# A change to a kernel

A Trainium2 kernel in Tile for eight cores. Each change is traced through the code before it is run; then its result is given, and at the end why.

## The inputs

From the reference program:

~~~python
kernel_name = 'mk_adaln_attn_ffn_d1_seqx_r8_47e517'
~~~

The reference program's inputs, by name, type and shape, before any split over the cores:

~~~text
x: bfloat16 [4, 256, 256]
fside_BxSxS_0: bfloat16 [4, 256, 256]
cond_512: bfloat16 [4, 64]
L0_cond_w: bfloat16 [256]
L0_cond_u: bfloat16 [256]
L0_attn_W_K: bfloat16 [16, 128, 256]
L0_attn_W_Q: bfloat16 [16, 128, 256]
L0_attn_W_V: bfloat16 [16, 128, 256]
L0_attn_W_O: bfloat16 [256, 2048]
L0_cond2_w: bfloat16 [256]
L0_cond2_u: bfloat16 [256]
L0_ffn_gate_w: bfloat16 [8, 256]
L0_ffn_expert_w: bfloat16 [8, 256, 256]
L0_ffn_expert_b: bfloat16 [8, 256]
~~~

## The kernel

This version passes the check below.

~~~python
import math
import concourse.bass as bass
from concourse import mybir
BF = mybir.dt.bfloat16
F32 = mybir.dt.float32
AF = mybir.ActivationFunctionType
ALU = mybir.AluOpType
AX = mybir.AxisListType
B, T, C = 4, 256, 256
E = 8
E30 = math.exp(30.0)
QSCALE = 1.0 / math.sqrt(128.0)
NEG = -1.0e10
def input_shard_spec():
    r8 = ("core_a", "core_b", "hbm")
    b4 = ("core_a", "core_b")
    return {
        "fside_BxSxS_0": (b4, None, "hbm"),
        "cond_512": (b4, None),
        "L0_cond_w": ("hbm",),
        "L0_cond_u": ("hbm",),
        "L0_cond2_w": ("hbm",),
        "L0_cond2_u": ("hbm",),
        "L0_attn_W_K": (r8, None, None),
        "L0_attn_W_Q": (r8, None, None),
        "L0_attn_W_V": (r8, None, None),
        "L0_attn_W_O": (None, r8),
    }
def kernel(tc, ins, outs):
    nc = tc.nc
    with (
        tc.sbuf_pool(name="c", bufs=1) as cp,
        tc.sbuf_pool(name="w", bufs=2) as wp,
        tc.psum_pool(name="ps", bufs=1) as pp,
    ):
        body(tc, nc, ins, outs, cp, wp, pp)
def body(tc, nc, ins, outs, cp, wp, pp):
    x, f_in = ins["x"], ins["fside_BxSxS_0"]
    out = outs[0]
    ET = mybir.EngineType
    groups = {"mm": [0, 1, 2], "s": [3, 4, 5], "pt": [6, 7]}
    turn = dict.fromkeys(groups, 0)
    def psum(tag, shape, dt):
        if tag in groups:
            g = groups[tag]
            bank = g[turn[tag] % len(g)]
            turn[tag] += 1
        else:
            bank = tag
        return pp.tile(shape, dt, name=f"bank{bank}", tag=f"bank{bank}", bufs=1)
    cond = cp.tile([128, 64], BF, name="cond")
    f_sb = cp.tile([128, 2, 128], BF, name="f_sb")
    wv_ = cp.tile([128, 4], BF, name="wv_")
    wq = cp.tile([128, 2, 256], BF, name="wq")
    wk = cp.tile([128, 2, 256], BF, name="wk")
    wv = cp.tile([128, 2, 256], BF, name="wv")
    wo = cp.tile([128, 2, 256], BF, name="wo")
    x_sb = cp.tile([128, 2, 128], BF, name="x_sb")
    ident = cp.tile([128, 128], BF, name="ident")
    cmask = cp.tile([128, 128], BF, name="cmask")
    col = lambda k: ins[k][:].rearrange("(c o) -> c o", o=1)
    engines = {ET.PE, ET.Activation, ET.DVE, ET.Pool, ET.SP}
    with tc.manual_schedule(engines=engines):
        nc.sync.dma_start(out=f_sb[:], in_=f_in[0, :, :].rearrange("(t p) c -> p t c", p=128))
        nc.gpsimd.dma_start(out=cond[:], in_=ins["cond_512"][0:1, :].to_broadcast([128, 64]))
        nc.scalar.dma_start(out=wv_[:, 0:1], in_=col("L0_cond_w"))
        nc.scalar.dma_start(out=wv_[:, 1:2], in_=col("L0_cond_u"))
        nc.scalar.preload_act_table_set("natural_log_exp_and_others")
        pid = nc.sync.partition_id()
        nc.sync.dma_start(
            out=x_sb[:],
            in_=x[bass.ds(pid // 2, 1), :, bass.ds((pid % 2) * 128, 128)].rearrange("b (t p) c -> p (b t) c", p=128),
        )
        for t, k in ((wq, "L0_attn_W_Q"), (wk, "L0_attn_W_K"), (wv, "L0_attn_W_V")):
            nc.sync.dma_start(out=t[:], in_=ins[k][:, :, :].rearrange("h p d -> p h d"))
        nc.sync.dma_start(out=wo[:], in_=ins["L0_attn_W_O"][:, :].rearrange("(t p) f -> p t f", p=128))
        nc.gpsimd.memset(ident[:], 0.0)
        nc.gpsimd.affine_select(
            out=ident[:], in_=ident[:], compare_op=ALU.not_equal, fill=1.0, base=0, pattern=[[-1, 128]], channel_multiplier=1
        )
        nc.gpsimd.dma_start(out=wv_[:, 2:3], in_=col("L0_cond2_w"))
        nc.gpsimd.dma_start(out=wv_[:, 3:4], in_=col("L0_cond2_u"))
        main(tc, nc, ins, out, cp, wp, psum, locals())
def main(tc, nc, ins, out, cp, wp, psum, L):
    x = ins["x"]
    cond, f_sb, wv_, wq, wk, wv, wo, x_sb, ident, pid, cmask = (
        L[k] for k in ("cond", "f_sb", "wv_", "wq", "wk", "wv", "wo", "x_sb", "ident", "pid", "cmask")
    )
    stack = cp.tile([128, 240], BF, name="stack")
    st16 = stack[:, 112:128]
    ones = cp.tile([1, 128], BF, name="ones")
    iota8 = cp.tile([128, 8], mybir.dt.uint32, name="iota8")
    nc.gpsimd.memset(cmask[:], 0.0)
    nc.gpsimd.affine_select(
        out=cmask[:], in_=cmask[:], compare_op=ALU.is_ge, fill=NEG, base=0, pattern=[[-1, 128]], channel_multiplier=1
    )
    nc.vector.memset(stack[:], 0.0)
    with nc.allow_low_precision("ones and zeros"):
        nc.vector.tensor_reduce(st16, ident[:].rearrange("p (r j) -> p j r", j=16), axis=AX.X, op=ALU.add)
    nc.gpsimd.memset(ones[:], 1.0)
    nc.gpsimd.iota(iota8[:], pattern=[[1, 8]], base=0, channel_multiplier=0)
    ssum = cp.tile([128, 1], F32, name="ssum")
    nc.vector.reduce_sum(ssum[:], cond[:], axis=AX.X)
    es = cp.tile([128, 1], F32, name="es")
    ew_ = cp.tile([128, 2], F32, name="ew_")
    de = cp.tile([128, 2], F32, name="de")
    dd = cp.tile([128, 2], F32, name="dd")
    fT_ps = psum("s", [128, 256], BF)
    for t in range(2):
        nc.tensor.transpose(fT_ps[:, 128 * t : 128 * t + 128], f_sb[:, t], ident[:])
    nc.scalar.activation(ew_[:, 0:1], wv_[:, 0:1], AF.Exp)
    nc.scalar.activation(es[:], ssum[:], AF.Exp, scale=-1.0)
    ek = cp.tile([128, T], F32, name="ek")
    nc.scalar.activation(ek[:], fT_ps[:], AF.Exp)
    nc.scalar.activation(de[:, 0:1], ew_[:, 0:1], AF.Exp, scale=-1.0)
    q2 = cp.tile([128, 1], F32, name="q2")
    nc.vector.tensor_scalar(q2[:], es[:], 1.0, 2.0, op0=ALU.add, op1=ALU.mult)
    tf = cp.tile([128, 1], F32, name="tf")
    nc.vector.reciprocal(tf[:], q2[:])
    ekc = cp.tile([128, T], F32, name="ekc")
    nc.vector.tensor_scalar_min(ekc[:], ek[:], E30)
    nc.vector.scalar_tensor_tensor(dd[:, 0:1], tf[:], 0.5, de[:, 0:1], op0=ALU.add, op1=ALU.mult)
    fT = cp.tile([128, T], BF, name="fT")
    nc.scalar.copy(fT[:], fT_ps[:])
    ekv = cp.tile([128, T], F32, name="ekv")
    nc.gpsimd.tensor_mul(ekv[:], ekc[:], fT[:])
    eu0 = cp.tile([128, T], F32, name="eu0")
    nc.scalar.activation(eu0[:], fT[:], AF.Exp, bias=wv_[:, 1:2])
    def scan(dst, src, i, rev):
        d = dd[:, i : i + 1].to_broadcast([128, T])
        o, s = (dst[:, ::-1], src[:, ::-1]) if rev else (dst[:, :], src[:, :])
        nc.vector.tensor_tensor_scan(o, d, s, 0.0, op0=ALU.mult, op1=ALU.add)
    df = cp.tile([128, T], BF, name="df")
    db = cp.tile([128, T], BF, name="db")
    nf = cp.tile([128, T], BF, name="nf")
    nb = cp.tile([128, T], BF, name="nb")
    cc1 = cp.tile([128, T], BF, name="cc1")
    cv1 = cp.tile([128, T], BF, name="cv1")
    scan(df, ekc, 0, False)
    xT_ps = psum("s", [128, 256], BF)
    for t in range(2):
        nc.tensor.transpose(xT_ps[:, 128 * t : 128 * t + 128], x_sb[:, t], ident[:])
    ex = cp.tile([128, T], F32, name="ex")
    nc.scalar.activation(ex[:], xT_ps[:], AF.Exp, scale=-1.0)
    ope = cp.tile([128, T], F32, name="ope")
    nc.gpsimd.tensor_scalar(ope[:], ex[:], 1.0, 1.0, op0=ALU.add, op1=ALU.mult)
    scan(db, ekc, 0, True)
    def dummies(n, tag="s"):
        ps = psum(tag, [128, 512], F32)
        for _ in range(n):
            nc.tensor.matmul(ps[:, 0:128], ident[:], ident[:], start=True, stop=True)
    def weight_T(w, swap):
        ps = psum("mm", [128, 2, 256], BF)
        for a in range(2):
            for b in range(2):
                i, j = (b, a) if swap else (a, b)
                nc.tensor.transpose(ps[:, i, 128 * j : 128 * j + 128], w[:, j, 128 * i : 128 * i + 128], ident[:])
        return ps
    def wcopy(ps, nm):
        t_ = cp.tile([128, 2, 256], BF, name=nm)
        nc.scalar.copy(t_[:], ps[:])
        return t_
    wqT = wcopy(weight_T(wq, False), "wqT")
    dummies(5)
    sc1 = cp.tile([128, 1], F32, name="sc1")
    nc.vector.tensor_scalar(sc1[:], tf[:], 0.4, 0.8, op0=ALU.mult, op1=ALU.add)
    nc.vector.scalar_tensor_tensor(cc1[:], eu0[:], E30, ekc[:], op0=ALU.min, op1=ALU.subtract)
    nc.gpsimd.tensor_mul(cv1[:], cc1[:], fT[:])
    scan(nf, ekv, 0, False)
    d_ps = psum("pt", [128, T], F32)
    for j, t_ in enumerate((df, db, cc1)):
        nc.tensor.matmul(d_ps[:], ident[:], t_[:], start=j == 0, stop=j == 2)
    nc.scalar.activation(ew_[:, 1:2], wv_[:, 2:3], AF.Exp)
    nc.scalar.activation(de[:, 1:2], ew_[:, 1:2], AF.Exp, scale=-1.0)
    eu1 = cp.tile([128, T], F32, name="eu1")
    nc.scalar.activation(eu1[:], fT[:], AF.Exp, bias=wv_[:, 3:4])
    lns = cp.tile([128, 1], F32, name="lns")
    nc.scalar.activation(lns[:], sc1[:], AF.Ln)
    nc.vector.scalar_tensor_tensor(dd[:, 1:2], tf[:], 0.5, de[:, 1:2], op0=ALU.add, op1=ALU.mult)
    dm = cp.tile([128, T], F32, name="dm")
    nc.vector.scalar_tensor_tensor(dm[:], d_ps[:], 1e-8, ope[:], op0=ALU.max, op1=ALU.mult)
    scan(nb, ekv, 0, True)
    f2 = [cp.tile([128, T], F32, name=nm) for nm in ("df2", "db2", "nf2", "nb2", "c2", "t1", "cv2", "t2", "l2", "rd2")]
    df2, db2, nf2, nb2, c2, t1, cv2, t2, l2, rd2 = f2
    nc.vector.scalar_tensor_tensor(c2[:], eu1[:], E30, ekc[:], op0=ALU.min, op1=ALU.subtract)
    ld = cp.tile([128, T], F32, name="ld")
    nc.scalar.activation(ld[:], dm[:], AF.Ln)
    rd = cp.tile([128, T], F32, name="rd")
    nc.scalar.activation(rd[:], ld[:], AF.Exp, scale=-1.0, bias=lns[:])
    wkT = wcopy(weight_T(wk, False), "wkT")
    dummies(3)
    n_ps = psum("pt", [128, T], F32)
    for j, t_ in enumerate((nf, cv1, nb)):
        nc.tensor.matmul(n_ps[:], ident[:], t_[:], start=j == 0, stop=j == 2)
    hT = []
    for g in range(2):
        t_ = cp.tile([128, 128], BF, name=f"hT{g}")
        nc.vector.tensor_mul(t_[:], n_ps[:, 128 * g : 128 * g + 128], rd[:, 128 * g : 128 * g + 128])
        hT.append(t_)
    hall = [cp.tile([128, 8, 128], BF, name=f"hall{g}") for g in range(2)]
    r2T = cp.tile([128, T], F32, name="r2T")
    r2all = cp.tile([128, 8, 32], F32, name="r2all")
    prt = cp.tile([128, 4, 2, 256], BF, name="prt")
    x2 = cp.tile([128, 256], BF, name="x2")
    xall = cp.tile([128, 8, 256], BF, name="xall")
    shared = [hall[0][:], hall[1][:], r2all[:], prt[:], xall[:]]
    with tc.collective(replica_groups=[list(range(8))], shared_outs=shared, sems=9) as cc:
        S = cc.sems
        for g in range(2):
            cc.remote_dma_broadcast_einops(hall[g][:], hT[g][:], remote_sem=S[g], repeat="R p f -> S p R f")
        wvT = wcopy(weight_T(wv, False), "wvT")
        woT = wcopy(weight_T(wo, True), "woT")
        gw = cp.tile([8, 256], BF, name="gw")
        nc.sync.dma_start(out=gw[:], in_=ins["L0_ffn_gate_w"][:, :])
        gwT = cp.tile([128, 2, 8], F32, name="gwT")
        gps = psum("mm", [128, 2, 8], BF)
        for ct in range(2):
            nc.tensor.transpose(gps[:, ct, :], gw[:, 128 * ct : 128 * ct + 128], ident[0:8, 0:8])
        nc.scalar.copy(gwT[:], gps[:])
        dummies(10)
        xr = cp.tile([128, 256], BF, name="xr")
        nc.sync.dma_start(
            out=xr[:],
            in_=x[:, :, :].rearrange("b (q r) f -> (b q) r f", r=8)[:, bass.ds(pid, 1), :].rearrange("q r f -> q (r f)"),
        )
        ebr = cp.tile([1, E * 256], BF, name="ebr")
        nc.sync.dma_start(out=ebr[:], in_=ins["L0_ffn_expert_b"][:, :].rearrange("(o e) f -> o (e f)", o=1))
        ew = cp.tile([128, E, 2, 256], BF, name="ew")
        scan(df2, ekc, 1, False)
        scan(db2, ekc, 1, True)
        scan(nf2, ekv, 1, False)
        scan(nb2, ekv, 1, True)
        nc.gpsimd.tensor_add(t1[:], c2[:], df2[:])
        nc.gpsimd.tensor_add(t1[:], t1[:], db2[:])
        for q in range(4):
            nc.gpsimd.memset(ew[0:1, 2 * q, 0, 0:1], 0.0)
        nc.gpsimd.tensor_mul(cv2[:], c2[:], fT[:])
        nc.gpsimd.tensor_add(t2[:], nf2[:], cv2[:])
        nc.gpsimd.tensor_add(t2[:], t2[:], nb2[:])
        for g in range(2):
            cc.wait_inc(S[g], 16, acquire=[hall[g][:]])
        hv = [h_[:].rearrange("p (b c) t -> p b c t", c=2) for h_ in hall]
        qT = [[None] * 2 for _ in range(2)]
        kT = [[None] * 2 for _ in range(2)]
        def proj(g, h, isq):
            w_ = wqT if isq else wkT
            ps = psum("mm", [128, 4, 128], F32)
            for dt in range(2):
                nc.tensor.matmul(ps[:], w_[:, dt, 128 * h : 128 * h + 128], hv[g][:, :, dt, :], start=dt == 0, stop=dt == 1)
            t_ = cp.tile([128, 4, 128], BF, name=f"{'q' if isq else 'k'}T{g}{h}")
            dve = (g, h, isq) in ((0, 0, False), (1, 0, True), (1, 0, False), (1, 1, False))
            if dve and isq:
                nc.vector.tensor_scalar(t_[:], ps[:], QSCALE, None, op0=ALU.mult)
            elif dve:
                nc.vector.tensor_copy(t_[:], ps[:])
            elif isq:
                nc.scalar.mul(t_[:], ps[:], QSCALE)
            else:
                nc.scalar.copy(t_[:], ps[:])
            (qT if isq else kT)[g][h] = t_
        sums0 = [cp.tile([128, 4], F32, name=f"sums0{h}") for h in range(2)]
        sums1 = [[cp.tile([128, 2], F32, name=f"sums1{h}{pr}") for pr in range(2)] for h in range(2)]
        P = [cp.tile([128, 2, 384], BF, name=f"P{b}") for b in range(B)]
        def S0mask(bank):
            s = psum(bank, [128, 4, 128], F32)
            nc.tensor.matmul(s[:], ident[:], cmask[:, None, :].to_broadcast([128, 4, 128]), start=True, stop=False)
            return s
        def S0(h, s):
            for b in range(4):
                nc.tensor.matmul(s[:, b, :], qT[0][h][:, b, :], kT[0][h][:, b, :], start=False, stop=b == 3)
            m = wp.tile([128, 4], F32, name="m0")
            nc.vector.tensor_reduce(m[:], s[:], axis=AX.X, op=ALU.max, negate=True)
            return s, m
        def E0(h, sm, bs):
            s, m = sm
            for b in bs:
                nc.scalar.activation(
                    P[b][:, h, 0:128], s[:, b, :], AF.Exp, bias=m[:, b : b + 1], accum_out=sums0[h][:, b : b + 1]
                )
        def S1(h, pr, bank):
            s = psum(bank, [128, 2, 2, 128], F32)
            for bb in range(2):
                b = 2 * pr + bb
                nc.tensor.matmul(s[:, bb, 0, :], qT[1][h][:, b, :], kT[0][h][:, b, :], start=True, stop=True)
                nc.tensor.matmul(s[:, bb, 1, :], qT[1][h][:, b, :], kT[1][h][:, b, :], start=True, stop=False)
                nc.tensor.matmul(s[:, bb, 1, :], ident[:], cmask[:], start=False, stop=True)
            m = wp.tile([128, 2], F32, name="m1", bufs=4)
            nc.vector.tensor_reduce(m[:], s[:].rearrange("p h k f -> p h (k f)"), axis=AX.X, op=ALU.max, negate=True)
            return s, m
        def E1(h, pr, sm):
            s, m = sm
            for bb in range(2):
                nc.scalar.activation(
                    P[2 * pr + bb][:, h, 128:384],
                    s[:, bb].rearrange("p k f -> p (k f)"),
                    AF.Exp,
                    bias=m[:, bb : bb + 1],
                    accum_out=sums1[h][pr][:, bb : bb + 1],
                )
        Pn = [cp.tile([128, 2, 384], BF, name=f"Pn{b}") for b in range(B)]
        rs0 = [cp.tile([128, 4], F32, name=f"rs0{h}") for h in range(2)]
        def recip0(h):
            nc.vector.reciprocal(rs0[h][:], sums0[h][:])
        def norm0(h, bs):
            rs = rs0[h]
            for b in bs:
                nc.gpsimd.tensor_scalar(
                    Pn[b][:, h, 0:128], P[b][:, h, 0:128], rs[:, b : b + 1], 1.0, op0=ALU.mult, op1=ALU.mult
                )
        rs1 = [[cp.tile([128, 2], F32, name=f"rs1{h}{pr}") for pr in range(2)] for h in range(2)]
        def recip1(h, pr):
            nc.vector.reciprocal(rs1[h][pr][:], sums1[h][pr][:])
        def norm1(h, b, dve=False):
            o, i, k = Pn[b][:, h, 128:384], P[b][:, h, 128:384], rs1[h][b // 2][:, b % 2 : b % 2 + 1]
            if dve:
                nc.vector.tensor_scalar(o, i, k, None, op0=ALU.mult)
            else:
                nc.gpsimd.tensor_scalar(o, i, k, 1.0, op0=ALU.mult, op1=ALU.mult)
        V = [None] * 4
        po_act = ()
        V_ps = [None] * 4
        def vproj(b):
            ps = psum((4, 2, 0, 1)[b], [128, 2, 256], F32)
            for tt in range(2):
                for dt in range(2):
                    nc.tensor.matmul(ps[:, tt, :], hv[tt][:, b, dt, :], wvT[:, dt, :], start=dt == 0, stop=dt == 1)
            V[b] = cp.tile([128, 2, 256], BF, name=f"V{b}")
            V_ps[b] = ps
        def vcopy(b, act):
            (nc.scalar.copy if act else nc.vector.tensor_copy)(V[b][:], V_ps[b][:])
        pts = [None] * 4
        def PTa(b):
            pts[b] = psum((5, 6, 7, 3)[b], [128, 2, 384], BF)
            for h in range(2):
                nc.tensor.transpose(pts[b][:, h, 0:128], Pn[b][:, h, 0:128], ident[:])
        def PTb(b):
            pt = pts[b]
            for h in range(2):
                for k in (1, 2):
                    nc.tensor.transpose(pt[:, h, 128 * k : 128 * k + 128], Pn[b][:, h, 128 * k : 128 * k + 128], ident[:])
            pT = wp.tile([128, 2, 384], BF, name="pT", bufs=4)
            nc.vector.tensor_copy(pT[:], pt[:])
            return pT
        def Z(b, pT):
            z = psum((4, 2, 0, 1)[b], [128, 2, 256], F32)
            for h in range(2):
                nc.tensor.matmul(z[:, h, :], V[b][:, 0, 128 * h : 128 * h + 128], pT[:, h, 0:256], start=True, stop=False)
                nc.tensor.matmul(
                    z[:, h, 128:256], V[b][:, 1, 128 * h : 128 * h + 128], pT[:, h, 256:384], start=False, stop=True
                )
            zT = wp.tile([128, 2, 256], BF, name="zT", bufs=4)
            nc.scalar.copy(
                zT[:].rearrange("p h (j s t) -> p (h j) s t", j=2, t=16), z[:].rearrange("p h (j t s) -> p (h j) s t", j=2, t=16)
            )
            return zT
        def O(b, zT):
            o = psum((5, 6, 7, 3)[b], [128, 2, 256], F32)
            for j in range(2):
                for h in range(2):
                    nc.tensor.matmul(o[:, j, :], zT[:, h, 128 * j : 128 * j + 128], woT[:, h, :], start=h == 0, stop=h == 1)
            po = wp.tile([128, 2, 256], BF, name="po", bufs=4)
            if b in po_act:
                nc.scalar.copy(po[:], o[:])
            else:
                nc.vector.tensor_copy(po[:], o[:])
            cc.remote_dma_broadcast_einops(
                prt[:, b], po[:], remote_sem=S[3 + b], rearrange="R (S p) j f -> S (R p) j f"
            )
        ys = []
        ys_of = ((0, 1), (2, 3), (4, 5), (6,), (7,))
        def ybias(q):
            es_ = ys_of[q]
            y = psum((4, 2, 0, 1, 5)[q], [128, len(es_), 256], F32)
            nc.tensor.matmul(
                y[:].rearrange("p e f -> p (e f)"),
                ones[:],
                ebr[:, 256 * es_[0] : 256 * es_[-1] + 256],
                start=True,
                stop=False,
            )
            ys.append(y)
        ma = S0mask(3)
        mb = S0mask(4)
        proj(0, 0, True)
        proj(0, 0, False)
        proj(0, 1, True)
        proj(0, 1, False)
        nc.vector.tensor_scalar_max(t1[:], t1[:], 1e-8)
        sa = S0(0, ma)
        nc.scalar.activation(l2[:], t1[:], AF.Ln, scale=2.0)
        nc.scalar.activation(rd2[:], l2[:], AF.Exp, scale=-1.0, bias=lns[:])
        nc.gpsimd.tensor_mul(
            r2T[:].rearrange("p (s j t) -> p j s t", j=2, t=16),
            t2[:].rearrange("p (j t s) -> p j s t", j=2, t=16),
            rd2[:].rearrange("p (j t s) -> p j s t", j=2, t=16),
        )
        cc.remote_dma_broadcast_einops(r2all[:], r2T[:], remote_sem=S[2], rearrange="R p (S t) -> S p R t")
        proj(1, 0, True)
        E0(0, sa, range(4))
        sb = S0(1, mb)
        proj(1, 0, False)
        for q in range(4):
            eq = slice(2 * q, 2 * q + 2)
            nc.sync.dma_start(
                out=ew[:, eq, :, :].rearrange("p e c f -> p (e c) f"),
                in_=ins["L0_ffn_expert_w"][eq, :, :].rearrange("e (c p) f -> p (e c) f", p=128),
            )
        proj(1, 1, True)
        E0(1, sb, range(4))
        proj(1, 1, False)
        recip0(0)
        norm0(0, range(4))
        sc = S1(0, 0, 5)
        E1(0, 0, sc)
        sd = S1(1, 0, 6)
        E1(1, 0, sd)
        se = S1(0, 1, 7)
        E1(0, 1, se)
        recip0(1)
        norm0(1, (0, 1))
        sf = S1(1, 1, 3)
        E1(1, 1, sf)
        vproj(0)
        vproj(1)
        recip1(0, 0)
        norm1(0, 0)
        norm1(0, 1)
        norm0(1, (2, 3))
        vcopy(0, False)
        recip1(1, 0)
        norm1(1, 0, True)
        norm1(1, 1, True)
        vcopy(1, False)
        vproj(2)
        vproj(3)
        PTa(0)
        PTa(1)
        recip1(0, 1)
        norm1(0, 2)
        norm1(0, 3)
        p0 = PTb(0)
        p1 = PTb(1)
        vcopy(2, True)
        PTa(2)
        z0 = Z(0, p0)
        PTa(3)
        z1 = Z(1, p1)
        recip1(1, 1)
        norm1(1, 2, True)
        norm1(1, 3, True)
        p2 = PTb(2)
        p3 = PTb(3)
        vcopy(3, True)
        O(0, z0)
        z2 = Z(2, p2)
        O(1, z1)
        z3 = Z(3, p3)
        O(2, z2)
        nc.scalar.preload_act_table_set("exp_and_others")
        O(3, z3)
        def busy(n):
            ps = psum(5, [128, 512], F32)
            for _ in range(n):
                nc.tensor.matmul(ps[:], ident[:], wqT[:].rearrange("p a f -> p (a f)"), start=True, stop=True)
        h2hi = cp.tile([128, 2, 128], BF, name="h2hi")
        h2f = cp.tile([128, 2, 128], F32, name="h2f")
        cc.wait_inc(S[2], 16, acquire=[r2all[:]])
        r2v = r2all[:].rearrange("p (b c) t -> p c b t", c=2)
        def x1T_h2(b0, b1):
            nb_ = b1 - b0
            ps = psum("pt", [128, 2, nb_ * 32], F32)
            for b in range(b0, b1):
                cc.wait_inc(S[3 + b], 16, acquire=[prt[:, b]])
            for ct in range(2):
                cs = slice(128 * ct, 128 * ct + 128)
                nc.tensor.matmul(
                    ps[:, ct, :], xr[:, cs], ident[:, 32 * b0 : 32 * b1], start=ct == 0, stop=False
                )
                for b in range(b0, b1):
                    for j in range(2):
                        o_ = 32 * (b - b0) + 16 * j
                        nc.tensor.matmul(
                            ps[:, ct, o_ : o_ + 16],
                            prt[:, b, j, cs],
                            st16,
                            start=False,
                            stop=ct == 1 and b == b1 - 1 and j == 1,
                        )
            t_ = cp.tile([128, 2, nb_, 32], F32, name=f"tx{b0}")
            nc.scalar.activation(t_[:].rearrange("p c b t -> p c (b t)"), ps[:], AF.Tanh, scale=0.5)
            for dst in (h2f, h2hi):
                if nb_ == 1:
                    nc.vector.scalar_tensor_tensor(
                        dst[:, :, 32 * b0 : 32 * b1], t_[:, :, 0], 1.0, r2v[:, :, b0, :], op0=ALU.add, op1=ALU.mult
                    )
                    continue
                for ct in range(2):
                    nc.vector.scalar_tensor_tensor(
                        dst[:, ct, 32 * b0 : 32 * b1].rearrange("p (b t) -> p b t", t=32),
                        t_[:, ct],
                        1.0,
                        r2v[:, ct, b0:b1, :],
                        op0=ALU.add,
                        op1=ALU.mult,
                    )
        acc = psum(3, [128, 256], F32)
        def acc_add(b):
            for j in range(2):
                k = 2 * b + j
                nc.tensor.matmul(acc[:], stack[:, 112 - 16 * k : 240 - 16 * k], prt[:, b, j, :], start=False, stop=False)
        for q in range(4):
            ybias(q)
        nc.tensor.matmul(acc[:], ident[:], xr[:], start=True, stop=False)
        busy(3)
        x1T_h2(0, 2)
        acc_add(0)
        acc_add(1)
        busy(1)
        x1T_h2(2, 3)
        acc_add(2)
        x1T_h2(3, 4)
        ybias(4)
        acc_add(3)
        lg = psum("pt", [128, 8], F32)
        def ymm(q, cts=(0, 1)):
            es_ = ys_of[q]
            for ct in cts:
                nc.tensor.matmul(
                    ys[q][:], h2hi[:, ct, :], ew[:, es_[0] : es_[-1] + 1, ct, :], start=False, stop=ct == 1
                )
        for ct in range(2):
            nc.tensor.matmul(lg[:], h2f[:, ct, :], gwT[:, ct, :], start=ct == 0, stop=ct == 1)
        for q in range(5):
            ymm(q)
        yb = [cp.tile([128, len(ys_of[q]), 256], BF, name=f"yb{q}") for q in range(4)]
        mx = cp.tile([128, 8], F32, name="mx")
        nc.vector.max(mx[:], lg[:])
        dl = cp.tile([128, 1], F32, name="dl")
        nc.vector.tensor_sub(dl[:], mx[:, 0:1], mx[:, 1:2])
        td = cp.tile([128, 1], F32, name="td")
        nc.scalar.activation(td[:], dl[:], AF.Tanh, scale=0.5)
        for q in range(2):
            nc.scalar.copy(yb[q][:], ys[q][:])
        ix = cp.tile([128, 8], mybir.dt.uint32, name="ix")
        nc.vector.max_index(ix[:], mx[:], lg[:])
        e12 = cp.tile([128, 2, 8], F32, name="e12")
        nc.vector.tensor_tensor(
            e12[:],
            iota8[:, None, :].to_broadcast([128, 2, 8]),
            ix[:, 0:2, None].to_broadcast([128, 2, 8]),
            op=ALU.is_equal,
        )
        eD = cp.tile([128, 8], F32, name="eD")
        nc.vector.tensor_sub(eD[:], e12[:, 0], e12[:, 1])
        eS = cp.tile([128, 8], F32, name="eS")
        nc.vector.tensor_add(eS[:], e12[:, 0], e12[:, 1])
        gates = cp.tile([128, 8], F32, name="gates")
        nc.vector.scalar_tensor_tensor(gates[:], eD[:], td[:], eS[:], op0=ALU.mult, op1=ALU.add)
        g7 = cp.tile([128, 1], F32, name="g7")
        nc.vector.tensor_scalar(g7[:], gates[:, 7:8], 0.5, None, op0=ALU.mult)
        nc.scalar.copy(yb[2][:], ys[2][:])
        nc.scalar.copy(yb[3][:], ys[3][:])
        for e in range(7):
            dg = cp.tile([128, 128], BF, name=f"dg{e}")
            eng = nc.gpsimd if e in (1, 4) else nc.vector
            eng.tensor_scalar(dg[:], ident[:], gates[:, e : e + 1], 0.5, op0=ALU.mult, op1=ALU.mult)
            nc.tensor.matmul(acc[:], dg[:], yb[e // 2][:, e % 2, :], start=False, stop=e == 6)
        y7 = cp.tile([128, 256], F32, name="y7")
        nc.vector.tensor_scalar(y7[:], ys[4][:, 0], g7[:], None, op0=ALU.mult)
        nc.vector.tensor_add(x2[:], acc[:], y7[:])
        for g in range(2):
            cc.remote_dma_broadcast_einops(
                xall[64 * g : 64 * g + 64], x2[64 * g : 64 * g + 64, :], remote_sem=S[7 + g], repeat="R p f -> S p R f"
            )
        for g in range(2):
            cc.wait_inc(S[7 + g], 16, acquire=[xall[64 * g : 64 * g + 64]])
            for h in range(2):
                o_ = 64 * g + 32 * h
                eng = nc.sync if h == 0 else nc.scalar
                eng.dma_start(
                    out=out[2 * g + h, :, :].rearrange("(q r) f -> q r f", r=8),
                    in_=xall[o_ : o_ + 32, :, :],
                )
~~~

## The check

Each version is built for the chip and then run in the instruction-level simulator with its race detector on. The run must end, and the outputs must be finite and agree with the reference within bounds. A version can fail by a data race, a semaphore race, a deadlock, NaN or inf, wrong values, a read of memory that it has not written, or a refusal by the build. The simulator fills memory that was never written with NaN and refuses most reads of bytes that still belong to an earlier tile. Tile gives a tile its slot at its first write; tiles of one tag take their slots in the order in which the code first writes them, while other ready work may be reordered; a deadlock over slots is found when the kernel is built.

## Change 1, to the kernel above

~~~diff
--- before.py
+++ after.py
@@ -88,7 +88,6 @@
     )
     stack = cp.tile([128, 240], BF, name="stack")
     st16 = stack[:, 112:128]
-    ones = cp.tile([1, 128], BF, name="ones")
     iota8 = cp.tile([128, 8], mybir.dt.uint32, name="iota8")
     nc.gpsimd.memset(cmask[:], 0.0)
     nc.gpsimd.affine_select(
@@ -97,7 +96,6 @@
     nc.vector.memset(stack[:], 0.0)
     with nc.allow_low_precision("ones and zeros"):
         nc.vector.tensor_reduce(st16, ident[:].rearrange("p (r j) -> p j r", j=16), axis=AX.X, op=ALU.add)
-    nc.gpsimd.memset(ones[:], 1.0)
     nc.gpsimd.iota(iota8[:], pattern=[[1, 8]], base=0, channel_multiplier=0)
     ssum = cp.tile([128, 1], F32, name="ssum")
     nc.vector.reduce_sum(ssum[:], cond[:], axis=AX.X)
@@ -223,8 +221,8 @@
             out=xr[:],
             in_=x[:, :, :].rearrange("b (q r) f -> (b q) r f", r=8)[:, bass.ds(pid, 1), :].rearrange("q r f -> q (r f)"),
         )
-        ebr = cp.tile([1, E * 256], BF, name="ebr")
-        nc.sync.dma_start(out=ebr[:], in_=ins["L0_ffn_expert_b"][:, :].rearrange("(o e) f -> o (e f)", o=1))
+        ebr = cp.tile([8, 256], BF, name="ebr")
+        nc.sync.dma_start(out=ebr[:], in_=ins["L0_ffn_expert_b"][:, :])
         ew = cp.tile([128, E, 2, 256], BF, name="ew")
         scan(df2, ekc, 1, False)
         scan(db2, ekc, 1, True)
@@ -368,17 +366,8 @@
             )
         ys = []
         ys_of = ((0, 1), (2, 3), (4, 5), (6,), (7,))
-        def ybias(q):
-            es_ = ys_of[q]
-            y = psum((4, 2, 0, 1, 5)[q], [128, len(es_), 256], F32)
-            nc.tensor.matmul(
-                y[:].rearrange("p e f -> p (e f)"),
-                ones[:],
-                ebr[:, 256 * es_[0] : 256 * es_[-1] + 256],
-                start=True,
-                stop=False,
-            )
-            ys.append(y)
+        def ynew(q):
+            ys.append(psum((4, 2, 0, 1, 5)[q], [128, len(ys_of[q]), 256], F32))
         ma = S0mask(3)
         mb = S0mask(4)
         proj(0, 0, True)
@@ -430,7 +419,6 @@
         recip1(1, 0)
         norm1(1, 0, True)
         norm1(1, 1, True)
-        vcopy(1, False)
         vproj(2)
         vproj(3)
         PTa(0)
@@ -440,15 +428,16 @@
         norm1(0, 3)
         p0 = PTb(0)
         p1 = PTb(1)
-        vcopy(2, True)
+        vcopy(1, True)
         PTa(2)
         z0 = Z(0, p0)
         PTa(3)
-        z1 = Z(1, p1)
         recip1(1, 1)
         norm1(1, 2, True)
         norm1(1, 3, True)
+        vcopy(2, False)
         p2 = PTb(2)
+        z1 = Z(1, p1)
         p3 = PTb(3)
         vcopy(3, True)
         O(0, z0)
@@ -462,74 +451,66 @@
             ps = psum(5, [128, 512], F32)
             for _ in range(n):
                 nc.tensor.matmul(ps[:], ident[:], wqT[:].rearrange("p a f -> p (a f)"), start=True, stop=True)
-        h2hi = cp.tile([128, 2, 128], BF, name="h2hi")
-        h2f = cp.tile([128, 2, 128], F32, name="h2f")
+        h2hi = cp.tile([128, 4, 2, 32], BF, name="h2hi")
+        h2f = cp.tile([128, 4, 2, 32], F32, name="h2f")
         cc.wait_inc(S[2], 16, acquire=[r2all[:]])
-        r2v = r2all[:].rearrange("p (b c) t -> p c b t", c=2)
+        r2v = r2all[:].rearrange("p (b c) t -> p b c t", c=2)
         def x1T_h2(b0, b1):
             nb_ = b1 - b0
-            ps = psum("pt", [128, 2, nb_ * 32], F32)
+            ps = psum("pt", [128, nb_, 2, 32], F32)
             for b in range(b0, b1):
                 cc.wait_inc(S[3 + b], 16, acquire=[prt[:, b]])
             for ct in range(2):
                 cs = slice(128 * ct, 128 * ct + 128)
                 nc.tensor.matmul(
-                    ps[:, ct, :], xr[:, cs], ident[:, 32 * b0 : 32 * b1], start=ct == 0, stop=False
+                    ps[:, :, ct, :],
+                    xr[:, cs],
+                    ident[:, 32 * b0 : 32 * b1].rearrange("p (b t) -> p b t", t=32),
+                    start=ct == 0,
+                    stop=False,
                 )
                 for b in range(b0, b1):
                     for j in range(2):
-                        o_ = 32 * (b - b0) + 16 * j
                         nc.tensor.matmul(
-                            ps[:, ct, o_ : o_ + 16],
+                            ps[:, b - b0, ct, 16 * j : 16 * j + 16],
                             prt[:, b, j, cs],
                             st16,
                             start=False,
                             stop=ct == 1 and b == b1 - 1 and j == 1,
                         )
-            t_ = cp.tile([128, 2, nb_, 32], F32, name=f"tx{b0}")
-            nc.scalar.activation(t_[:].rearrange("p c b t -> p c (b t)"), ps[:], AF.Tanh, scale=0.5)
+            t_ = cp.tile([128, nb_, 2, 32], F32, name=f"tx{b0}")
+            nc.scalar.activation(t_[:], ps[:], AF.Tanh, scale=0.5)
             for dst in (h2f, h2hi):
-                if nb_ == 1:
-                    nc.vector.scalar_tensor_tensor(
-                        dst[:, :, 32 * b0 : 32 * b1], t_[:, :, 0], 1.0, r2v[:, :, b0, :], op0=ALU.add, op1=ALU.mult
-                    )
-                    continue
-                for ct in range(2):
-                    nc.vector.scalar_tensor_tensor(
-                        dst[:, ct, 32 * b0 : 32 * b1].rearrange("p (b t) -> p b t", t=32),
-                        t_[:, ct],
-                        1.0,
-                        r2v[:, ct, b0:b1, :],
-                        op0=ALU.add,
-                        op1=ALU.mult,
-                    )
+                nc.vector.scalar_tensor_tensor(
+                    dst[:, b0:b1], t_[:], 1.0, r2v[:, b0:b1], op0=ALU.add, op1=ALU.mult
+                )
         acc = psum(3, [128, 256], F32)
         def acc_add(b):
             for j in range(2):
                 k = 2 * b + j
                 nc.tensor.matmul(acc[:], stack[:, 112 - 16 * k : 240 - 16 * k], prt[:, b, j, :], start=False, stop=False)
-        for q in range(4):
-            ybias(q)
         nc.tensor.matmul(acc[:], ident[:], xr[:], start=True, stop=False)
-        busy(3)
+        busy(2)
         x1T_h2(0, 2)
         acc_add(0)
         acc_add(1)
         busy(1)
         x1T_h2(2, 3)
         acc_add(2)
+        busy(1)
         x1T_h2(3, 4)
-        ybias(4)
         acc_add(3)
+        for q in range(5):
+            ynew(q)
         lg = psum("pt", [128, 8], F32)
         def ymm(q, cts=(0, 1)):
             es_ = ys_of[q]
             for ct in cts:
                 nc.tensor.matmul(
-                    ys[q][:], h2hi[:, ct, :], ew[:, es_[0] : es_[-1] + 1, ct, :], start=False, stop=ct == 1
+                    ys[q][:], h2hi[:, :, ct, :], ew[:, es_[0] : es_[-1] + 1, ct, :], start=ct == 0, stop=ct == 1
                 )
         for ct in range(2):
-            nc.tensor.matmul(lg[:], h2f[:, ct, :], gwT[:, ct, :], start=ct == 0, stop=ct == 1)
+            nc.tensor.matmul(lg[:], h2f[:, :, ct, :], gwT[:, ct, :], start=ct == 0, stop=ct == 1)
         for q in range(5):
             ymm(q)
         yb = [cp.tile([128, len(ys_of[q]), 256], BF, name=f"yb{q}") for q in range(4)]
@@ -560,11 +541,20 @@
         nc.vector.tensor_scalar(g7[:], gates[:, 7:8], 0.5, None, op0=ALU.mult)
         nc.scalar.copy(yb[2][:], ys[2][:])
         nc.scalar.copy(yb[3][:], ys[3][:])
+        gh = cp.tile([128, 8], BF, name="gh")
+        nc.vector.tensor_scalar(gh[:], gates[:], 0.5, None, op0=ALU.mult)
+        gT_ps = psum("pt", [8, 128], BF)
+        nc.tensor.transpose(gT_ps[:], gh[:], ident[:])
+        gT = cp.tile([8, 128], BF, name="gT")
         for e in range(7):
             dg = cp.tile([128, 128], BF, name=f"dg{e}")
             eng = nc.gpsimd if e in (1, 4) else nc.vector
+            if e == 2:
+                nc.vector.tensor_copy(gT[:], gT_ps[:])
             eng.tensor_scalar(dg[:], ident[:], gates[:, e : e + 1], 0.5, op0=ALU.mult, op1=ALU.mult)
             nc.tensor.matmul(acc[:], dg[:], yb[e // 2][:, e % 2, :], start=False, stop=e == 6)
+            if e == 3:
+                nc.tensor.matmul(acc[:], gT[:], ebr[:], start=False, stop=False)
         y7 = cp.tile([128, 256], F32, name="y7")
         nc.vector.tensor_scalar(y7[:], ys[4][:, 0], g7[:], None, op0=ALU.mult)
         nc.vector.tensor_add(x2[:], acc[:], y7[:])
~~~

### Trace

1. The hunks in order.
 - `ones` and its Pool memset are removed.
 - `ebr` changes from `[1, 2048]` to `[8, 256]`, filled by a plain DMA.
 - `ybias` is replaced by `ynew`, which only names `ys` tiles on banks 4, 2, 0, 1, 5.
 - `vcopy(1)` moves from DVE to ACT and comes after `PTb(1)`. `vcopy(2)` moves from ACT to DVE and comes before `PTb(2)`. `Z(1, p1)` moves after `PTb(2)`.
 - `h2hi`, `h2f`, `r2v`, the `x1T_h2` PSUM tile and `t_` change layout from (c, b t) to (b, c, t). One `scalar_tensor_tensor` per destination replaces the split.
 - `busy` counts go from 3, 1 to 2, 1, 1. The `ybias` calls go. `ymm` starts with `start=ct == 0`, and the lhsT slices become `h2hi[:, :, ct, :]` and `h2f[:, :, ct, :]`.
 - `gh`, `gT_ps` and `gT` are new, with one more matmul into `acc`.

2. Removed names. The only reader of `ones` was `ybias`, and all its calls (`for q in range(4)` and `ybias(4)`) are gone. `ebr` had the same single reader; its new reader is `nc.tensor.matmul(acc[:], gT[:], ebr[:], ...)`. The old source rearrange `(o e) f -> o (e f)` with o=1 gave 8·256 elements, so the source is `[8, 256]` and matches the new tile. All 8 partitions are written by that DMA before the read, and both are tile accesses for which dependencies are tracked. No wait on a collective semaphore went with the removed block.

3. V copies and bank 2. Does `Z(1)` overwrite bank 2 before `V_ps[1]` has been copied? Code order is `vproj(1)` (bank 2), `vcopy(1, True)`, then `Z(1, p1)`, whose first write takes bank 2. The copy is the last reader of the old tile and precedes that write. `V[1]` is filled by the same copy before Z reads it. For b=2, `vproj(2)` writes bank 0, `vcopy(2, False)` reads it on DVE, and `Z(2, p2)` comes later. For b=3, bank 1 is copied by ACT before `Z(3, p3)`.

4. Could the new order make a cycle?
 - ACT order: E1 calls, `vcopy(1)`, zT0, zT1, `vcopy(3)`, zT2, zT3.
 - DVE order: p0 copy, p1 copy, `recip1(1, 1)`, `norm1(1, 2)`, `norm1(1, 3)`, `vcopy(2)`, p2 copy, p3 copy.
 - PE order: vproj 2 and 3, PTa 0 and 1, PTb 0 and 1, PTa2, Z0, PTa3, PTb2, Z1, PTb3, O0, Z2, O1, Z3.
 PTb2 waits on DVE `norm1(1, 2)` and Pool `norm1(0, 2)`. `recip1(1, 1)` waits on `E1(1, 1)`, which is early on ACT. Z1 waits on ACT `vcopy(1)` and on the p1 copy, both earlier. `vcopy(1)` needs only `vproj(1)`. Every wait points backward in the printed order. The pT and zT rings have 4 buffers for 4 tiles, so neither wraps.

5. Bank 5 runs the `dummies(5)` tile, S1, PTa(0), O(0), three `busy` tiles, then `ys[4]`. Each `busy` writes with `start=True` and is never read; `ys[4]` is first written in `ymm(4)`, after the third. Banks 4, 2, 0, 1 pass from z0..z3 to `ys[0..3]`; the zT copies precede `ymm` in code.

6. The "pt" turns are d_ps 6, n_ps 7, x1T(0,2) 6, x1T(2,3) 7, x1T(3,4) 6, lg 7, gT_ps 6. The last reader of x1T(3,4) is its Tanh, which comes before `gT_ps` is written; `lg` stays in bank 7 for `max` and `max_index`. No live tile is displaced.

7. Accumulation in `x1T_h2`. For b0=0, the first matmul writes `ps[:, :, 0, :]`: two runs of 32 fp32 at elements 0 and 64, with `start=True`. The Trainium skill's PSUM page says this clears the bits of the whole bank in the written quadrants, and that a strided output sets bits only in the columns it addresses. The prt matmuls then add at `ps[:, b - b0, 0, 16j:...]`, for example b=1, j=1 at elements 80..95, inside the second run. For ct=1, runs 32..63 and 96..127 have clear bits, so `start=False` overwrites and the prt matmuls add. The tile is 128·4 = 512 bytes, within one bank. With nb_=1 the runs are 0..31 and 32..63. All columns are written before Tanh.

8. Index agreement. The moving operand is `ident[:, 0:64]` as `[p, 2, 32]`, in (b, t) order, matching the output. Old element (ct, 32·b + 16j + t) is now (b, ct, 16j + t). `r2all` index 2b + c becomes `r2v[:, b, c, :]`, the same element as the old `p c b t`. In `dst[:, b0:b1]`, b takes 0..1, then 2, then 3, so all four blocks are filled before `lg` and `ymm`.

9. Are the 3-free-dim operands legal in `scalar_tensor_tensor`? `dst[:, 0:2]`, `t_` and `r2v[:, 0:2]` are each `[128, 2, 2, 32]` and contiguous per partition. The free dims number three, and the skill's SBUF page describes an operand as a start address with a 4-D tensor layout of step/count pairs. All are in SBUF and start at partition 0, so no quadrant differs.

10. Stationary operand `h2hi[:, :, ct, :]`: 4 runs of 32 with step 64, 128 columns in (b, t) order, which is the old column 32b+t. Dim 0 remains the partition. Later dims are plain element steps, which the engine encoding allows. No other lhsT in this kernel has two free dims, `h2f[:, :, ct, :]` apart, so a builder shape check remains the open point; no printed line forbids it. `lg` uses the fp32 form with the same columns.

11. `ymm`: ct=0 has `start=True`, ct=1 adds. Each `ys` tile sits alone in its bank (at most 2·256·4 = 2048 bytes), so the clear hits no open group.

12. Bias through the gates. `gh` is 0.5·gates in bf16, `[128, 8]`. The transpose gives `[8, 128]` in bf16, matching the input dtype, and 128 columns is an even, unit-step run. It lands in bank 6, away from `acc` in bank 3, so its bit clearing cannot touch `acc`. The copy fills all of `gT` at e=2. At e=3 the K=8 matmul adds `sum_e 0.5·gates_e·b_e` to `acc`, for e=0..7. Old terms carried the bias inside `yb` for e=0..6 and inside `ys[4]` for e=7; both lose it now and each gets it once from `gT`. Expert 7 is therefore covered even though it is outside the dg loop.

13. Order around these additions. PE runs transpose, dg0, dg1, dg2, dg3, gT, dg4..dg6. DVE runs gh, dg0, gT copy, dg2, dg3 and onward. The gT copy waits on the transpose, which waits on gh, earlier on DVE. PE's dg1 waits on Pool, which needs only gates. No cycle forms. `start=False` keeps `acc` accumulating, and `stop=e == 6` stays on the last matmul.
 Does K=8 beside K=128 in bank 3 make row tiles collide? Both use row group 0, so the arrays overlap and cannot be separate concurrent tiles; the skill adds that matmuls start and complete in program order.

14. Rounding: the gate was already rounded to bf16 in dg, so gh adds an error of the same size on a bias term. The router path through `h2f` and `lg` remains fp32.

15. Weighing: no race, cycle, lost bias or stale bank was found. The riskiest new access is the two-run start in `ps[:, :, ct, :]`, closed by `start=ct == 0` clearing the whole bank once. The remaining doubt is builder acceptance of the strided stationary operand in step 10. The forecast is a pass.

Verdict before the run: it passes the check (chance of passing: 86 in 100).

### Result

The version was refused by the build.

~~~text
AssertionError: matmul: the stationary operand (lhsT) lowers to [[256, 128], [64, 4], [1, 32]], which must be a [K, M] pattern with exactly one free dimension (got 3 dims including the partition dim); slice or rearrange lhsT so its free dims merge (the compiler back end: "RHS AP can only have one free dimension")
~~~

## Why change 1 failed

Another version passed the same check. Against the failing version (the hunks that bear on the fault; one other is left out):

~~~diff
--- before.py
+++ after.py
@@ -451,38 +456,38 @@
             ps = psum(5, [128, 512], F32)
             for _ in range(n):
                 nc.tensor.matmul(ps[:], ident[:], wqT[:].rearrange("p a f -> p (a f)"), start=True, stop=True)
-        h2hi = cp.tile([128, 4, 2, 32], BF, name="h2hi")
-        h2f = cp.tile([128, 4, 2, 32], F32, name="h2f")
-        cc.wait_inc(S[2], 16, acquire=[r2all[:]])
-        r2v = r2all[:].rearrange("p (b c) t -> p b c t", c=2)
+        h2hi = cp.tile([128, 2, 128], BF, name="h2hi")
+        h2f = cp.tile([128, 2, 128], F32, name="h2f")
         def x1T_h2(b0, b1):
             nb_ = b1 - b0
-            ps = psum("pt", [128, nb_, 2, 32], F32)
+            ps = psum("pt", [128, 2, nb_ * 32], F32)
             for b in range(b0, b1):
                 cc.wait_inc(S[3 + b], 16, acquire=[prt[:, b]])
             for ct in range(2):
                 cs = slice(128 * ct, 128 * ct + 128)
                 nc.tensor.matmul(
-                    ps[:, :, ct, :],
+                    ps[:, ct, :],
                     xr[:, cs],
-                    ident[:, 32 * b0 : 32 * b1].rearrange("p (b t) -> p b t", t=32),
+                    ident[:, 32 * b0 : 32 * b1],
                     start=ct == 0,
                     stop=False,
                 )
                 for b in range(b0, b1):
                     for j in range(2):
+                        o_ = 32 * (b - b0) + 16 * j
                         nc.tensor.matmul(
-                            ps[:, b - b0, ct, 16 * j : 16 * j + 16],
+                            ps[:, ct, o_ : o_ + 16],
                             prt[:, b, j, cs],
                             st16,
                             start=False,
                             stop=ct == 1 and b == b1 - 1 and j == 1,
                         )
-            t_ = cp.tile([128, nb_, 2, 32], F32, name=f"tx{b0}")
+            t_ = cp.tile([128, 2, nb_ * 32], F32, name=f"tx{b0}")
             nc.scalar.activation(t_[:], ps[:], AF.Tanh, scale=0.5)
+            sl = slice(32 * b0, 32 * b1)
             for dst in (h2f, h2hi):
                 nc.vector.scalar_tensor_tensor(
-                    dst[:, b0:b1], t_[:], 1.0, r2v[:, b0:b1], op0=ALU.add, op1=ALU.mult
+                    dst[:, :, sl], t_[:], 1.0, r2c[:, :, sl], op0=ALU.add, op1=ALU.mult
                 )
         acc = psum(3, [128, 256], F32)
         def acc_add(b):
@@ -507,10 +512,10 @@
             es_ = ys_of[q]
             for ct in cts:
                 nc.tensor.matmul(
-                    ys[q][:], h2hi[:, :, ct, :], ew[:, es_[0] : es_[-1] + 1, ct, :], start=ct == 0, stop=ct == 1
+                    ys[q][:], h2hi[:, ct, :], ew[:, es_[0] : es_[-1] + 1, ct, :], start=ct == 0, stop=ct == 1
                 )
         for ct in range(2):
-            nc.tensor.matmul(lg[:], h2f[:, :, ct, :], gwT[:, ct, :], start=ct == 0, stop=ct == 1)
+            nc.tensor.matmul(lg[:], h2f[:, ct, :], gwT[:, ct, :], start=ct == 0, stop=ct == 1)
         for q in range(5):
             ymm(q)
         yb = [cp.tile([128, len(ys_of[q]), 256], BF, name=f"yb{q}") for q in range(4)]
~~~

The build reports a stationary operand that lowers to `[[256, 128], [64, 4], [1, 32]]`. The change made `h2hi` and `h2f` `[128, 4, 2, 32]`, so a partition row is 4·2·32 = 256 elements. The slices `h2hi[:, :, ct, :]` and `h2f[:, :, ct, :]` leave four blocks at step 64, each of 32 contiguous elements. The blocks would merge into one free dim only if the step were 32; the other `ct` half lies between them.

The deciding rule comes from the message: lhsT must be a `[K, M]` pattern with exactly one free dimension. Both operands lower to the same pattern, so the message does not name the matmul. Likely it is the `lg` one, which the code writes before the `ymm` calls. The SBUF page of the Trainium skill describes a general operand as start plus step/count pairs in a 4-D layout; the message is narrower for a stationary operand.

The repair restores `[128, 2, 128]`, so `h2hi[:, ct, :]` and `h2f[:, ct, :]` are 128 elements at step 1. In place of `r2v` it reads `r2c[:, :, sl]`, indexed in the order of `h2f` and `h2hi`; the lines that fill `r2c` are not printed here. This cures the fault, because the refused pattern is gone.

On a chip. The build refuses this version, so no program exists and nothing reaches a chip.

The trace in hindsight. Step 10 went wrong. It wrote out the refused pattern, "4 runs of 32 with step 64", and noted "No other lhsT in this kernel has two free dims". It also argued "Later dims are plain element steps, which the engine encoding allows" and set the rest down as a builder shape check that "no printed line forbids". It took the general operand layout to hold for lhsT as well. The shapes in the diff gave the whole pattern before the run. The one-free-dim rule itself stands only in the message, so it had to be known as a builder rule. Step 15 then ranked the PSUM access `ps[:, :, ct, :]` as riskiest, although the stationary operand was the one left open.

Step 13 holds: the K=8 matmul uses row group 0, while K=128 spans all four, so they overlap in group 0. Step 14 is false for expert 7: its old bias sat in `ys[4]` and was scaled by the fp32 `g7`, so its gate was not rounded to bf16 before. That has no part in the refusal. The trace named no second fault.

To carry over. When a layout change puts another index between the columns of a matmul's lhsT, lower the slice to step/count pairs and check that its free dims merge into one. Several free dims being legal in other operands does not settle it for the stationary one.
